# A change to a kernel

A Trainium2 kernel in raw Bass for eight cores. Each change is traced through the code before it is run; then its result is given, and at the end why.

## The inputs

From the reference program:

~~~python
kernel_name = 'mk_seq_postln_d1_jaxref_r8_8a362b'
~~~

The reference program's inputs, by name, type and shape, before any split over the cores:

~~~text
L0_attn_x: float32 [16, 512, 128]
L0_attn_Wq: float32 [128, 128]
L0_attn_bq: float32 [128]
L0_attn_Wk: float32 [128, 128]
L0_attn_bk: float32 [128]
L0_attn_Wv: float32 [128, 128]
L0_attn_bv: float32 [128]
L0_attn_Wo: float32 [128, 128]
L0_attn_bo: float32 [128]
L0_attn_Wks: float32 [128]
L0_attn_bks: float32 []
L0_ffn_gate_w: float32 [8, 128]
L0_ffn_w1: float32 [8, 128, 128]
L0_ffn_w2: float32 [8, 128, 128]
L0_ffn_w3: float32 [8, 128, 128]
L0_ffn_w1s: float32 [1, 128, 128]
L0_ffn_w2s: float32 [1, 128, 128]
L0_ffn_w3s: float32 [1, 128, 128]
~~~

## The kernel

This version passes the check below. Parts that the changes do not touch are left out, as marked.

~~~python
from contextlib import ExitStack
import numpy as np
import concourse.bass as bass
from concourse import mybir
ALU = mybir.AluOpType
ACT = mybir.ActivationFunctionType
F32 = mybir.dt.float32
BF16 = mybir.dt.bfloat16
F32R = mybir.dt.float32r
AX_X = mybir.AxisListType.X
CORES = 8
P = 128
BATCH, T, C = 16, 512, 128
SEQS = BATCH // CORES
HEADS = 16
HS = C // HEADS
KEEP = 64
QB = 64
NBLK = T // QB
NCAND = NBLK - 1
TURNS = SEQS * NBLK
EXPERTS = 8
# ... lines 23 to 30 left out
MASKED = -1e30
KVS = 2 * C + 1
HALVES = 2
SLOTS = HEADS // HALVES
PAIRS = SLOTS // 2
GRP = 4
VW = C + 2 * HS
VRING = 3
KRING = 3
# ... lines 40 to 46 stand in the diff
    r = np.arange(P)[:, None]
    c = np.arange(P)[None, :]
    u = r % QB
    t = {
        "ident": (r == c),
        "before": (r < c),
# ... lines 53 to 58 stand in the diff
        "odd": (r // HS % 2 == np.arange(2)[None, :]),
        "head": (r // HS % SLOTS == np.arange(SLOTS)[None, :]),
    }
    return np.concatenate([np.asarray(t[n], np.float32).reshape(P, w) for n, w in CONST_PARTS], axis=1)
def post_ln_layer(nc, x, x_t, wq_t, bq, w_kvs, b_kvs, wo_t, bo, gate_t, w1, w3, w2, consts, out):
    gate_dram = nc.dram_tensor("gate_dram", (UNITS, EXPERTS, UTOK), F32, kind="Internal").ap()
    with ExitStack() as ctx:
        def sb(name, shape, dt=F32):
            return ctx.enter_context(nc.sbuf_tensor(name, shape, dt))
        def bank(name):
            return ctx.enter_context(nc.psum_tensor(name, [P, 512], F32))
        def sem(name):
            return ctx.enter_context(nc.semaphore(name))
        table = sb("table", [P, sum(w for _, w in CONST_PARTS)])
        at, tables = 0, {}
        for n, w in CONST_PARTS:
            tables[n] = table[:, at:at + w]
            at += w
        ident = tables["ident"]
        ident_bf = sb("ident_bf", [P, P], BF16)
# ... lines 79 to 84 stand in the diff
        wkvs_sb = sb("wkvs_sb", [P, KVS])
        bias_all = sb("bias_all", [P, KVS])
        bias_new = sb("bias_new", [P, KVS])
        wo2 = sb("wo2", [P, 2, C])
        bo_sb = sb("bo_sb", [P, C])
        gate_w = sb("gate_w", [P, EXPERTS])
        w_hi = sb("w_hi", [P, 2, NE, HIDDEN], F32R)
        w_lo = sb("w_lo", [P, 2, NE, HIDDEN], F32R)
# ... lines 93 to 110 stand in the diff
        perm = sb("perm", [P, KEEP])
# ... lines 112 to 118 stand in the diff
        z1 = sb("z1", [P, UNITS, UT, C])
        stats = sb("stats", [P, 2, UT, 6])
        mv = sb("mv", [P, 2, UT, 2])
# ... lines 122 to 139 left out
        gate_b = [sb("gate_b", [P, EXPERTS, UTOK]),
                  qbd_bf[:].rearrange("p s k j q -> p (s k j q)").bitcast(F32).rearrange("p (e t) -> p e t", e=EXPERTS)]
        n_in = 2 * NE * HIDDEN
        arrivals = gate_b[0][:].rearrange("p e t -> p (e t)")
# ... lines 144 to 150 stand in the diff
        y_sb = xn_sb[:].rearrange("p s t c -> p (s t) c").rearrange("p (u j) c -> p u j c", j=UT)
        bank_a = [bank("bank_a0"), bank("bank_a1")]
        bank_b = [bank("bank_b0"), bank("bank_b1")]
# ... lines 154 to 160 stand in the diff
        gate_out = sem("gate_out")
        gate_in = [sem("gate_in0"), sem("gate_in1")]
        y_out = sem("y_out")
        q_done, kv_done, tp_done, count_done = sem("q_done"), sem("kv_done"), sem("tp_done"), sem("count_done")
        a_done, b_done, o_done, y_done = sem("a_done"), sem("b_done"), sem("o_done"), sem("y_done")
        x1t_done, logit_done, gatet_done = sem("x1t_done"), sem("logit_done"), sem("gatet_done")
# ... lines 167 to 173 stand in the diff
        tables_ready, ones_zeroed = sem("tables_ready"), sem("ones_zeroed")
        qbf_ready, qhi_ready, q_lo_done = sem("qbf_ready"), sem("qhi_ready"), sem("q_lo_done")
        kvs_ready, ties_done, beats_ready = sem("kvs_ready"), sem("ties_done"), sem("beats_ready")
        perm_ready, mask_ready, max_ready = sem("perm_ready"), sem("mask_ready"), sem("max_ready")
        rden_done, attn_ready, z1_ready = sem("rden_done"), sem("attn_ready"), sem("z1_ready")
        stats_done, mv_ready, x1_ready = sem("stats_done"), sem("mv_ready"), sem("x1_ready")
# ... lines 180 to 199 stand in the diff
                eng.wait_ge(s, count)
        def turn_of(i):
            return i % SEQS, i // SEQS
        def cand_of(k):
# ... lines 204 to 211 stand in the diff
            half = TILES // UNITS
            return t // half, half * s + t % half
        def mask_of(s, k):
            return mask0[:] if k == 0 else mask[:, s, k - 1, :]
        def banks_of(n):
            return bank_a if n % 2 == 0 else bank_b
# ... lines 218 to 220 left out
        @block.sync
        def _(sp):
            sp.dma_start(xt_sb[:, 0, :], x_t[0]).then_inc(xt_in[0], 16)
# ... lines 224 to 233 stand in the diff
                sp.wait_ge(gate_out, 16 * u + 16)
                if u == 0:
                    sp.wait_ge(w_lo_ready, len(W_PIECES))
                    sp.wait_ge(wo2_ready, 1)
                else:
                    sp.wait_ge(a_done, HALVES * TURNS)
                for part, e in enumerate((slice(0, GATES_FIRST), slice(GATES_FIRST, EXPERTS))):
                    sp.dma_start(gate_b[u][:, e, :].rearrange("p e t -> p (e t)"),
# ... lines 242 to 244 left out
            for u in range(UNITS):
                sp.wait_ge(y_ready, u + 1)
                for s in range(SEQS):
                    sp.dma_start(out[s].rearrange("(t p) c -> p t c", p=P)[:, half * u:half * (u + 1), :],
                                 y_sb[:, u, half * s:half * (s + 1), :]).then_inc(y_out, 16)
            sp.wait_ge(y_out, 16 * UNITS * SEQS)
        @block.gpsimd
# ... lines 252 to 273 stand in the diff
                pool.tensor_copy(
                    vals[:, s, c % VRING].rearrange("p (r w) -> p r w", w=VW)[:, :, 0:C].rearrange(
                        "p r (g m) -> p r g m", g=GRP)[:, :, :, 0:2 * HS],
                    kvs[:, s, c % 2, C:2 * C].rearrange("p (g r i) -> p r g i", g=GRP, r=2)).then_inc(vals_ready, 1)
            def weigh(i):
                pool.wait_ge(exp_done, HALVES * i + 2)
                e = probs[0:QB, i % 2]
                pool.tensor_tensor(e, e, tables["times"][0:QB, :].unsqueeze(1).to_broadcast([QB, HEADS, QB]),
                                   ALU.mult).then_inc(weighted, 1)
            def inverse_deviation(u, sets, moments_ready, added, ready):
                pool.wait_ge(moments_ready, u + 1)
                pool.tensor_tensor(var[:, sets], mv[:, sets, :, 1], eps[:], ALU.add).then_inc(added, 1)
                pool.wait_ge(added, u + 1)
                pool.tensor_tensor(rstd[:, sets], var[:, sets], minus_half[:], ALU.pow).then_inc(ready, 1)
            def scale_x(n):
# ... lines 289 to 293 left out
                wait(pool, x_lo_ready[n % 2], n // 2)
                pool.tensor_tensor(x_of(n), x1t[:, u, :], gate_b[u][:, ORDER[e], :], ALU.mult).then_inc(xe_ready, 1)
            def lower_x(n):
                pool.wait_ge(x_hi_ready, n + 1)
                pool.tensor_tensor(x_lo[:, n % 2, :], x_of(n), x_hi[:, n % 2, :], ALU.subtract).then_inc(x_lo_ready[n % 2], 1)
# ... lines 299 to 322 stand in the diff
                if 0 <= i - W_LO_AT < len(W_PIECES):
                    w, of = W_PIECES[i - W_LO_AT]
                    pool.wait_ge(w_hi_ready, i - W_LO_AT + 1)
                    pool.tensor_tensor(w_lo[:, w, of, :], w_in[:, w, of, :], w_hi[:, w, of, :], ALU.subtract).then_inc(w_lo_ready, 1)
# ... lines 327 to 338 left out
        def _(pe):
            def mm(out_, lhs, rhs, start=True, stop=True):
                return pe.matmul(out_, lhs, rhs, start=start, stop=stop, skip_group_check=True)
            m_read = [q_lo_done, 0]
            def use_bank_m(reader, count_after):
                wait(pe, *m_read)
                m_read[:] = reader, count_after
            def queries(s):
                pe.wait_ge(xt_in[s], 16)
                use_bank_m(q_lo_done, s + 1)
                mm(bank_m[:], wq_sb[:], xt_sb[:, s, :]).then_inc(q_done, 1)
            def project(s, c):
                if c == 1:
                    pe.wait_ge(xt_in[s], 16)
                    mm(bank_kv[s][:, 0:KVS], xt_sb[:, s, 0:P], wkvs_sb[:]).then_inc(kv_done, 1)
                    return
                pe.wait_ge(mask_ready, nth(s, c - 1))
                mm(bank_kv[s][KEEP:P, 0:KVS], xt_sb[:, s, QB * c:QB * (c + 1)], wkvs_sb[:])
                pe.wait_ge(perm_ready, nth(s, c - 1))
                mm(bank_kv[s][0:KEEP, 0:KVS], perm[:], kvs[:, s, (c - 1) % 2, :]).then_inc(kv_done, 1)
# ... lines 359 to 365 stand in the diff
                mm(bank_kv[s][:, 3 * P:4 * P], seen_bf[:], beats[:], stop=False)
                mm(bank_kv[s][:, 3 * P:4 * P], ident_bf[:], future_bf[:], start=False).then_inc(count_done, 1)
# ... lines 368 to 402 stand in the diff
                s, k = turn_of(i)
                c = cand_of(k)
                wait(pe, attn_ready, i)
                pe.wait_ge(vals_ready, nth(s, c))
                pe.wait_ge(exp_done, HALVES * i + 2)
                if k == 0:
                    pe.wait_ge(weighted, s + 1)
                for col in range(2):
                    for r in range(2):
                        for g in range(GRP):
                            rows = slice(32 * g, 32 * g + 32)
                            lhs = ones_pair[:, r, :] if col else vals[:, s, c % VRING, C * r + 32 * g:C * r + 32 * g + 32]
                            h = 4 * g + 2 * r
                            last = mm(bank_o[rows, P * col:P * (col + 1)], lhs,
                                      probs[:, i % 2, h:h + 2, :].rearrange("p h q -> p (h q)"),
                                      start=col == 0 and r == 0, stop=r == 1)
                last.then_inc(o_done, 1)
            def project_out(s, t):
                n = nth_tile(s, t)
                pe.wait_ge(attn_ready, SEQS * (2 * t + 1) + s + 1)
# ... lines 423 to 425 left out
                for h in range(2):
                    last = mm(bank_m[:, 0:C], attn[:, s, h].rearrange("p k q -> p (k q)"), wo2[:, h, :],
                              start=h == 0, stop=h == 1)
                last.then_inc(y_done, 1)
            def turn_x1(u):
                pe.wait_ge(x1_ready, u + 1)
                use_bank_m(x1t_ready, u + 1)
                for t in range(UT):
                    last = pe.transpose(bank_m[:, t * P:(t + 1) * P], x1[:, u, t, :], ident)
                last.then_inc(x1t_done, 1)
            def gate_logits(u):
                use_bank_m(lsub_ready, u + 1)
                for t in range(UT):
                    last = mm(bank_m[:, EXPERTS * t:EXPERTS * (t + 1)], x1t[:, u, t * P:(t + 1) * P], gate_w[:])
                last.then_inc(logit_done, 1)
            def turn_gates(u):
                pe.wait_ge(gate_ready, u + 1)
                use_bank_m(gate_rows_ready, u + 1)
                for t in range(UT):
                    last = pe.transpose(bank_m[0:EXPERTS, t * P:(t + 1) * P], gate[:, t, :], ident)
                last.then_inc(gatet_done, 1)
            def up(n):
                e = ORDER[n % NE]
                if n == 0:
                    pe.wait_ge(max_ready, HALVES * TURNS)
                    pe.wait_ge(w_lo_ready, len(W_PIECES))
                elif n == 1:
                    pe.wait_ge(exp_done, HALVES * TURNS)
# ... lines 454 to 456 left out
                hi, lo = x_hi[:, n % 2, :], x_lo[:, n % 2, :]
                for w, (bank_, done) in enumerate(zip(banks_of(n), (g_done, u_done))):
                    mm(bank_[:], w_hi[:, w, e, :], hi, stop=False)
                    mm(bank_[:], w_hi[:, w, e, :], lo, start=False, stop=False)
                    mm(bank_[:], w_lo[:, w, e, :], hi, start=False).then_inc(done, 1)
            def down(n):
                u, e = n // NE, n % NE
# ... lines 464 to 470 stand in the diff
                if e == NE - 1:
                    last.then_inc(ffn_done, 1)
            pe.wait_ge(wq_in, 16 * N_WQ)
            queries(0)
            pe.wait_ge(wkvs_in, 16)
            for s in range(SEQS):
# ... lines 477 to 479 left out
            pe.wait_ge(tables_ready, 1)
            for i in range(TURNS + 2):
                s, k = turn_of(i)
                s1, k1 = turn_of(i - 1)
# ... lines 484 to 487 left out
                if i == 0:
                    queries(1)
                if i == 14:
                    turn_gates(0)
                if i < TURNS and k < NCAND:
                    count(s, k + 1)
                if 1 <= i <= TURNS:
                    logits_b(i - 1)
                if i >= 4 and turn_of(i - 4)[1] % 2 == 1:
                    project_out(turn_of(i - 4)[0], turn_of(i - 4)[1] // 2)
                if i < TURNS and k + 2 <= NCAND:
                    project(s, k + 2)
                if i == 0:
                    turn(1, 1)
                if i >= TURNS:
                    up(i - TURNS)
                if i == 12:
                    turn_x1(0)
                if i == 13:
                    gate_logits(0)
# ... lines 508 to 522 left out
        @block.scalar
        def _(act):
# ... lines 525 to 559 stand in the diff
                               bank_b[g][:], ACT.Exp, scale=SCALE).then_inc(exp_done, 1)
            def copy_x1t(u):
                act.wait_ge(x1t_done, u + 1)
                act.wait_ge(kv_done, nth(SEQS - 1, NCAND))
                act.activation(x1t[:, u], bank_m[:], ACT.Copy).then_inc(x1t_ready, 1)
# ... lines 565 to 567 left out
            def copy_gates(u):
                act.wait_ge(gatet_done, u + 1)
                wait(act, gate_out, 16 * u)
# ... lines 571 to 577 stand in the diff
                else:
                    act.wait_ge(x1t_ready, n // NE + 1)
                act.activation(x_hi[:, n % 2, :], x_of(n), ACT.Copy).then_inc(x_hi_ready, 1)
            def tanh(n):
                act.wait_ge(g_done, n + 1)
                if n < 2:
                    act.wait_ge(o_done, TURNS - 1)
                wait(act, hid_ready, n - 1)
                act.activation(tanh_g[:, n % 2], banks_of(n)[0][:], ACT.Tanh, scale=0.5).then_inc(tanh_done, 1)
            for s in range(SEQS):
                queries(s)
                keys(s, 1)
            for i in range(TURNS + 1):
                if 1 <= i and turn_of(i - 1)[1] + 2 <= NCAND:
# ... lines 592 to 605 stand in the diff
                    w, of = W_PIECES[i - W_HI_AT]
                    act.wait_ge(weights_in, 16 * N_WEIGHTS)
                    act.activation(w_hi[:, w, of, :], w_in[:, w, of, :], ACT.Copy).then_inc(w_hi_ready, 1)
# ... lines 609 to 623 left out
                    copy_gates(1)
        @block.vector
# ... lines 626 to 631 stand in the diff
            dve.wait_ge(table_in, 16)
            dve.tensor_copy(ident_bf[:], ident)
# ... lines 634 to 655 stand in the diff
                own = kvs[:, s, c % 2, 2 * C:KVS]
# ... lines 657 to 686 stand in the diff
                dve.reciprocal(rden[:].rearrange("p h q -> p (h q)"), bank_o[:, P:2 * P]).then_inc(rden_done, 1)
                dve.wait_ge(rden_done, i + 1)
                if k >= 2 and k % 2 == 0:
                    dve.wait_ge(y_done, nth_tile(s, k // 2 - 1))
                dve.tensor_tensor(attn[:, s, :, k % 2, :], bank_o[:, 0:P].rearrange("p (h q) -> p h q", h=2), rden[:],
                                  ALU.mult).then_inc(attn_ready, 1)
            def residual(s, t):
# ... lines 694 to 698 left out
                dve.tensor_tensor(z1[:, u, j, :], bank_m[:, 0:C], xn_sb[:, s, t, :], ALU.add).then_inc(z1_ready, 1)
            def moments(u, sets, z, summed, ready):
# ... lines 701 to 703 left out
                for t in range(UT):
                    last = dve.bn_aggr(mv[:, sets, t, :], stats[:, sets, t, :])
                last.then_inc(ready, 1)
# ... lines 707 to 709 left out
            def norm1(u):
                dve.wait_ge(rstd_ready, u + 1)
                for t in range(UT):
                    last = dve.tensor_scalar(x1[:, u, t, :], z1[:, u, t, :], mv[:, 0, t, 0:1], rstd[:, 0, t:t + 1],
                                             ALU.subtract, ALU.mult)
                last.then_inc(x1_ready, 1)
            def norm2_moments(u):
                dve.wait_ge(ffn_done, u + 1)
                dve.tensor_tensor(z2[:, u], bank_kv[u][:].rearrange("p (t c) -> p t c", c=C), x1[:, u], ALU.add).then_inc(z2_ready, 1)
                dve.wait_ge(z2_ready, u + 1)
                moments(u, 1, z2[:, u], stats2_done, mv2_ready)
            def norm2(u):
                dve.wait_ge(rstd2_ready, u + 1)
                for t in range(UT):
                    last = dve.tensor_scalar(y_sb[:, u, t, :], z2[:, u, t, :], mv[:, 1, t, 0:1], rstd[:, 1, t:t + 1],
                                             ALU.subtract, ALU.mult)
                last.then_inc(y_ready, 1)
# ... lines 727 to 729 left out
            def gates_shift(u):
                logits = bank_m[:, 0:UT * EXPERTS].rearrange("p (t e) -> p t e", e=EXPERTS)
                dve.wait_ge(logit_done, u + 1)
                dve.tensor_reduce(lmax[:], logits, AX_X, ALU.max).then_inc(gate_step, 1)
                dve.wait_ge(gate_step, GATE_STEPS * u + 1)
                dve.tensor_tensor(lsub[:], logits, lmax[:].unsqueeze(2).to_broadcast(over_e),
                                  ALU.subtract).then_inc(lsub_ready, 1)
# ... lines 737 to 741 left out
            def gates_softmax(u):
# ... lines 743 to 749 left out
                gate_chain(u, dve.tensor_tensor(ee, ee, tables["lower8"].unsqueeze(1).to_broadcast(
                    [P, UT, EXPERTS ** 2]), ALU.mult), 6)
            def gates_choose(u):
                other, own = pairs_of_scores()
                gate_chain(u, dve.tensor_tensor(better[:], other, own, ALU.is_gt), 7)
                gate_chain(u, dve.tensor_tensor(better[:], better[:], equal[:], ALU.add), 8)
                gate_chain(u, dve.tensor_reduce(rank8[:], better[:], AX_X, ALU.add), 9)
# ... lines 757 to 764 stand in the diff
                gated = tanh_g[:, n % 2]
                bank_of_g, bank_of_u = banks_of(n)
                dve.scalar_tensor_tensor(gated, gated, 1.0, bank_of_g[:], ALU.add, ALU.mult).then_inc(gated_done, 1)
                dve.wait_ge(u_done, n + 1)
                dve.wait_ge(gated_done, n + 1)
                dve.scalar_tensor_tensor(hid[:, n % 2, :], gated, 0.5, bank_of_u[:], ALU.mult, ALU.mult).then_inc(hid_ready, 1)
# ... lines 771 to 808 stand in the diff
                    last.then_inc(wo2_ready, 1)
                if i == 11:
# ... lines 811 to 872 left out
~~~

## The check

Each version is built for the chip and then run in the instruction-level simulator with its race detector on. The run must end, and the outputs must be finite and agree with the reference within bounds. A version can fail by a data race, a semaphore race, a deadlock, NaN or inf, wrong values, a read of memory that it has not written, or a refusal by the build. The simulator fills memory that was never written with NaN and refuses most reads of bytes that still belong to an earlier tile. The race detector takes semaphore waits and drains, with what follows from them, as order. Queue order serves between TensorE's matmuls and transposes, except in the row-tile case below; on another engine it does not order a compute instruction's write after an earlier compute instruction's read, whatever the distance. It also counts as data races, when nothing orders them, two engines on one PSUM bank and 32-partition quadrant, reads included; two matmuls from different row tiles of one tiling mode into one bank and quadrant; and two Pool instructions in which different Q7 cores both read or both write the same 16 partitions, the cores being counted from each operand's start partition. A wait on an engine's compute instruction covers its earlier compute instructions. Most reads of SBUF or PSUM bytes last written under another tensor's name are refused, padding included.

## Change 1, to the kernel above

~~~diff
--- before.py
+++ after.py
@@ -40,7 +40,8 @@
 SHARED = EXPERTS
 ORDER = [SHARED] + list(range(EXPERTS))
 N_UP = UNITS * NE
-CONST_PARTS = [("ident", P), ("before", P), ("seen", P), ("future", P), ("future0", P),
+BIG = -MASKED
+CONST_PARTS = [("ident", P), ("before", P), ("seen", P), ("future", P), ("future0", P), ("minus_same", P),
                ("slot", KEEP), ("times", QB), ("lower8", EXPERTS * EXPERTS), ("head", SLOTS),
                ("odd", 2)]
 def shape_constants():
@@ -53,6 +54,7 @@
         "seen": (r < KEEP) | (r - KEEP <= c % QB),
         "future": KEEP * (c - KEEP > u),
         "future0": (c > u),
+        "minus_same": -1 * (u == c % QB),
         "slot": np.broadcast_to(P - 1 - np.arange(KEEP), (P, KEEP)),
         "times": np.where(np.arange(QB)[None, :] == r, KEEP - np.arange(QB)[None, :], 1),
         "lower8": np.broadcast_to(np.tril(np.ones((EXPERTS, EXPERTS)), -1).reshape(1, -1), (P, EXPERTS ** 2)),
@@ -79,6 +81,8 @@
         negid_bf = sb("negid_bf", [P, P], BF16)
         seen_bf = sb("seen_bf", [P, P], BF16)
         future_bf = sb("future_bf", [P, P], BF16)
+        minus_same_bf = sb("minus_same_bf", [P, P], BF16)
+        too_many = sb("too_many", [P, 1])
         ones_pair = sb("ones_pair", [P, 2, 32])
         wq_sb = sb("wq_sb", [P, C])
         bq_sb = sb("bq_sb", [P, 1])
@@ -93,18 +97,15 @@
         w2_sb = sb("w2_sb", [P, NE, C])
         xt_sb = sb("xt_sb", [P, SEQS, T])
         xn_sb = sb("xn_sb", [P, SEQS, TILES, C])
-        q_hi = sb("q_hi", [P, SEQS, T], F32R)
-        q_lo = sb("q_lo", [P, SEQS, T], F32R)
+        q_hl = sb("q_hl", [P, SEQS, NBLK, 2, QB], F32R)
         q_bf = sb("q_bf", [P, SEQS, T], BF16)
-        qbd_hi = sb("qbd_hi", [P, SEQS, NBLK, SLOTS, QB], F32R)
-        qbd_lo = sb("qbd_lo", [P, SEQS, NBLK, SLOTS, QB], F32R)
+        qbd_hl = sb("qbd_hl", [P, SEQS, NBLK, 2, SLOTS, QB], F32R)
         qbd_bf = sb("qbd_bf", [P, SEQS, NBLK, SLOTS, QB], BF16)
         kvs = sb("kvs", [P, SEQS, 2, KVS])
         vals = sb("vals", [P, SEQS, VRING, 2 * VW])
-        kt = sb("kt", [P, HALVES, P])
-        kt_hi = sb("kt_hi", [P, SEQS, KRING, HALVES, P], F32R)
-        kt_lo = sb("kt_lo", [P, SEQS, KRING, HALVES, P], F32R)
-        kt_bf = sb("kt_bf", [P, SEQS, KRING, HALVES, P], BF16)
+        kt_hi = sb("kt_hi", [P, SEQS, KRING, P], F32R)
+        kt_lo = sb("kt_lo", [P, SEQS, KRING, P], F32R)
+        kt_bf = sb("kt_bf", [P, SEQS, KRING, P], BF16)
         ties = sb("ties", [P, P])
         beats = sb("beats", [P, P], BF16)
         wins = sb("wins", [P, 1])
@@ -112,7 +113,7 @@
         mask0 = sb("mask0", [P, P], BF16)
         mask = sb("mask", [P, SEQS, NCAND, P], BF16)
         rowmax = sb("rowmax", [P, 2, HALVES, PAIRS])
-        maxmask = sb("maxmask", [P, HALVES, PAIRS, P], BF16)
+        maxmask = sb("maxmask", [P, 2, HALVES, PAIRS, P], BF16)
         probs = sb("probs", [P, 2, HEADS, QB])
         rden = sb("rden", [P, 2, QB])
         attn = sb("attn", [P, SEQS, 2, 2, QB])
@@ -144,7 +145,8 @@
         w_in = arrivals[:, 0:n_in].rearrange("p (w e h) -> p w e h", w=2, e=NE)
         wo_in = arrivals[:, n_in:n_in + C]
         xe = sb("xe", [P, 2, UTOK])
-        x_hi, x_lo = q_hi, q_lo
+        halves_of_x = q_hl[:].rearrange("p s k v q -> p s (k v q)").rearrange("p s (w t) -> p s w t", w=2)
+        x_hi, x_lo = halves_of_x[:, :, 0, :], halves_of_x[:, :, 1, :]
         tanh_g = probs[:, 0].rearrange("p h q -> p (h q)").rearrange("p (b t) -> p b t", t=UTOK)
         hid = probs[:, 1].rearrange("p h q -> p (h q)").rearrange("p (b t) -> p b t", t=UTOK)
         z2 = z1
@@ -154,7 +156,8 @@
         bank_kv = [bank("bank_kv0"), bank("bank_kv1")]
         bank_o = bank("bank_o")
         bank_m = bank("bank_m")
-        wq_in, wkvs_in, bias_in = sem("wq_in"), sem("wkvs_in"), sem("bias_in")
+        wq_in, wkvs_in, bias_in, late_bias_in = sem("wq_in"), sem("wkvs_in"), sem("bias_in"), sem("late_bias_in")
+        spread_bf_in, spread_hl_in = [sem("spread_bf_in0"), sem("spread_bf_in1")], [sem("spread_hl_in0"), sem("spread_hl_in1")]
         table_in, weights_in = sem("table_in"), sem("weights_in")
         xt_in = [sem(f"xt_in{s}") for s in range(SEQS)]
         xn_in = sem("xn_in")
@@ -167,7 +170,7 @@
         g_done, u_done, ffn_done = sem("g_done"), sem("u_done"), sem("ffn_done")
         q_ready, kt_ready, exp_done = sem("q_ready"), sem("kt_ready"), sem("exp_done")
         qlo_ready, maxmask_ready = sem("qlo_ready"), sem("maxmask_ready")
-        dve_maxmask_ready = sem("dve_maxmask_ready")
+        qbd_zeroed = sem("qbd_zeroed")
         x1t_ready, lexp_ready, gate_rows_ready = sem("x1t_ready"), sem("lexp_ready"), sem("gate_rows_ready")
         tanh_done, x_hi_ready, w_hi_ready = sem("tanh_done"), sem("x_hi_ready"), sem("w_hi_ready")
         wo2_ready = sem("wo2_ready")
@@ -180,20 +183,20 @@
         gate_step, lsub_ready, gate_ready = sem("gate_step"), sem("lsub_ready"), sem("gate_ready")
         gated_done, hid_ready, x_lo_ready = sem("gated_done"), sem("hid_ready"), [sem("x_lo_ready0"), sem("x_lo_ready1")]
         z2_ready, stats2_done, mv2_ready, y_ready = sem("z2_ready"), sem("stats2_done"), sem("mv2_ready"), sem("y_ready")
-        half_set, vals_zeroed, kt_zeroed = sem("half_set"), sem("vals_zeroed"), sem("kt_zeroed")
-        kt_lo_ready, vals_ready = sem("kt_lo_ready"), sem("vals_ready")
+        half_set, vals_zeroed = sem("half_set"), sem("vals_zeroed")
+        kt_lo_ready, kt_hi_ready, vals_ready = sem("kt_lo_ready"), sem("kt_hi_ready"), sem("vals_ready")
         weighted, res_ready, w_lo_ready = sem("weighted"), sem("res_ready"), sem("w_lo_ready")
         var_done, rstd_ready = sem("var_done"), sem("rstd_ready")
         var2_done, rstd2_ready, xe_ready = sem("var2_done"), sem("rstd2_ready"), sem("xe_ready")
-        N_WQ, N_WEIGHTS = 2, 7
+        N_WQ, N_WEIGHTS = 2, 5
         GATES_FIRST = 2
         HALF_ROWS = [slice(P // HALVES * g, P // HALVES * (g + 1)) for g in range(HALVES)]
-        ACT_PAIRS = [PAIRS, PAIRS - 2]
         FIRST = 2
-        N_SPREADS = SEQS * (NBLK - FIRST + 1)
+        SPREAD = 16 * HEADS
+        ZEROING = 3
         W_PIECE = NE // 3
         W_PIECES = [(w, slice(e, e + W_PIECE)) for w in range(2) for e in range(0, NE, W_PIECE)]
-        W_HI_AT, W_LO_AT = 4, 5
+        W_HI_AT, W_LO_AT = 7, 8
         BY_POOL = (6,)
         def wait(eng, s, count):
             if count > 0:
@@ -204,8 +207,8 @@
             return max(k, 1)
         def nth(s, c):
             return SEQS * (c - 1) + s + 1
-        def nth_spread(s, k):
-            return SEQS * max(k - FIRST + 1, 0) + s + 1
+        def head_rows(h):
+            return slice(HS * h, HS * (h + 1))
         def nth_tile(s, t):
             return SEQS * t + s + 1
         def place(s, t):
@@ -224,10 +227,22 @@
             sp.dma_start(wkvs_sb[:], w_kvs).then_inc(wkvs_in, 16)
             sp.dma_start(table[:], consts).then_inc(table_in, 16)
             sp.dma_start(xt_sb[:, 1, :], x_t[1]).then_inc(xt_in[1], 16)
-            for dst, src in [(w_in[:, 0], w1), (w_in[:, 1], w3), (w2_sb[:], w2), (wo_in, wo_t), (gate_w[:], gate_t)]:
-                sp.dma_start(dst, src).then_inc(weights_in, 16)
             for s in range(SEQS):
                 sp.dma_start(xn_sb[:, s], x[s].rearrange("(t p) c -> p t c", p=P)).then_inc(xn_in, 16)
+            sp.wait_ge(qbd_zeroed, ZEROING)
+            for s in range(SEQS):
+                sp.wait_ge(q_ready, s + 1)
+                for h in range(HEADS):
+                    sp.dma_start(qbd_bf[head_rows(h), s, FIRST:NBLK, h % SLOTS, :],
+                                 q_bf[head_rows(h), s, FIRST * QB:T].rearrange("p (k q) -> p k q", q=QB)
+                                 ).then_inc(spread_bf_in[s], 16)
+                sp.wait_ge(q_lo_done, s + 1)
+                for h in range(HEADS):
+                    sp.dma_start(qbd_hl[head_rows(h), s, FIRST:NBLK, :, h % SLOTS, :].rearrange("p k v q -> p (k v) q").bitcast(F32),
+                                 q_hl[head_rows(h), s, FIRST:NBLK].rearrange("p k v q -> p (k v) q").bitcast(F32)
+                                 ).then_inc(spread_hl_in[s], 16)
+            for dst, src in [(wo_in, wo_t), (gate_w[:], gate_t), (w_in[:, 0], w1), (w_in[:, 1], w3), (w2_sb[:], w2)]:
+                sp.dma_start(dst, src).then_inc(weights_in, 16)
             for u in range(UNITS):
                 sp.wait_ge(gate_rows_ready, u + 1)
                 sp.dma_start(gate_dram[u], gate_rows[:]).then_inc(gate_out, 16)
@@ -252,22 +267,30 @@
         def _(pool):
             pool.memset(minus_half[:], -0.5).then_inc(half_set, 1)
             pool.memset(eps[:], EPS).then_inc(half_set, 1)
-            pool.memset(kt_bf[:], 0.0).then_inc(kt_zeroed, 1)
-            pool.memset(kt_hi[:].bitcast(F32), 0.0).then_inc(kt_zeroed, 1)
-            pool.memset(kt[:], 0.0).then_inc(kt_zeroed, 1)
+            pool.memset(too_many[:], -(KEEP - 0.5) * BIG).then_inc(half_set, 1)
             pool.memset(vals[:], 0.0).then_inc(vals_zeroed, 1)
-            pool.wait_ge(half_set, 2)
+            pool.memset(qbd_hl[:, 0, FIRST:NBLK].bitcast(F32), 0.0).then_inc(qbd_zeroed, 1)
+            pool.memset(qbd_hl[:, 1, FIRST:NBLK - 3].bitcast(F32), 0.0).then_inc(qbd_zeroed, 1)
+            pool.wait_ge(half_set, 3)
             pool.wait_ge(vals_zeroed, 1)
-            pool.wait_ge(kt_zeroed, 3)
-            def spread(src, dst, s, blocks, done):
-                shape = [P, blocks.stop - blocks.start, SLOTS, QB]
+            def spread_lo(s):
+                shape = [P, FIRST, SLOTS, QB]
                 pool.tensor_tensor(
-                    dst[:, s, blocks],
-                    src[:, s].rearrange("p (k q) -> p k q", q=QB)[:, blocks].unsqueeze(2).to_broadcast(shape),
-                    tables["head"].unsqueeze(1).unsqueeze(3).to_broadcast(shape), ALU.mult).then_inc(done, 1)
-            def split_keys(s, c):
-                pool.wait_ge(kt_ready, nth(s, c))
-                pool.tensor_tensor(kt_lo[:, s, c % KRING], kt[:], kt_hi[:, s, c % KRING], ALU.subtract).then_inc(kt_lo_ready, 1)
+                    qbd_hl[:, s, 0:FIRST, 1], q_hl[:, s, 0:FIRST, 1].unsqueeze(2).to_broadcast(shape),
+                    tables["head"].unsqueeze(1).unsqueeze(3).to_broadcast(shape), ALU.mult).then_inc(qlo_ready, 1)
+            def chosen(s, c):
+                pool.wait_ge(beats_ready, nth(s, c))
+                wait(pool, kv_done, nth(s, c) - 1 if c > 1 else s)
+                pool.tensor_scalar(perm[:], tables["slot"], wins[:], None, ALU.is_equal).then_inc(perm_ready, 1)
+            def max_less_mask(i):
+                s, k = turn_of(i)
+                if k > 0:
+                    pool.wait_ge(mask_ready, nth(s, k))
+                for g in range(HALVES):
+                    pool.wait_ge(max_ready, HALVES * i + g + 1)
+                    wait(pool, b_done, HALVES * (i - 2) + g + 1 if i > 1 else 0)
+                    pool.tensor_tensor(maxmask[:, i % 2, g], rowmax[:, i % 2, g].unsqueeze(2).to_broadcast([P, PAIRS, P]),
+                                       mask_of(s, k).unsqueeze(1).to_broadcast([P, PAIRS, P]), ALU.add).then_inc(maxmask_ready, 1)
             def spread_values(s, c):
                 pool.wait_ge(kvs_ready, nth(s, c))
                 wait(pool, o_done, SEQS * (c - VRING) + s + 1 if c > VRING else 0)
@@ -299,24 +322,20 @@
             pool.wait_ge(table_in, 16)
             for s in range(SEQS):
                 pool.wait_ge(q_lo_done, s + 1)
-                spread(q_lo, qbd_lo, s, slice(0, FIRST), qlo_ready)
-                split_keys(s, 1)
+                spread_lo(s)
                 spread_values(s, 1)
             for i in range(TURNS + 2):
                 s, k = turn_of(i)
+                if i < TURNS and k < NCAND:
+                    chosen(s, k + 1)
+                if 1 <= i and turn_of(i - 1)[1] + 2 <= NCAND:
+                    spread_values(turn_of(i - 1)[0], turn_of(i - 1)[1] + 2)
                 if i in (1, 2):
                     weigh(i - 1)
-                if 1 <= i and turn_of(i - 1)[1] + 2 <= NCAND:
-                    s1, k1 = turn_of(i - 1)
-                    split_keys(s1, k1 + 2)
-                    spread_values(s1, k1 + 2)
-                if i < TURNS and k + FIRST < NBLK:
-                    blocks = slice(k + FIRST, k + FIRST + 1)
-                    pool.wait_ge(qbf_ready, nth_spread(SEQS - 1, 0))
-                    spread(q_bf, qbd_bf, s, blocks, qbf_ready)
-                    spread(q_lo, qbd_lo, s, blocks, qlo_ready)
+                if i < TURNS:
+                    max_less_mask(i)
                 if i in (3, 4):
-                    pool.wait_ge(weights_in, 16 * N_WEIGHTS)
+                    pool.wait_ge(late_bias_in, 32)
                     pool.wait_ge(xn_in, 16 * SEQS)
                     pool.tensor_tensor(xn_sb[:, i - 3], xn_sb[:, i - 3], bo_sb[:].unsqueeze(1).to_broadcast([P, TILES, C]),
                                        ALU.add).then_inc(res_ready, 1)
@@ -359,7 +378,7 @@
             def turn(s, c):
                 pe.wait_ge(kvs_ready, nth(s, c))
                 pe.transpose(bank_kv[s][:, 3 * P:4 * P], kvs[:, s, c % 2, 2 * C:KVS].to_broadcast([P, P]), ident)
-                use_bank_m(kt_ready, nth(s, c))
+                use_bank_m(kt_lo_ready, nth(s, c))
                 pe.transpose(bank_m[:, 0:P], kvs[:, s, c % 2, 0:C], ident).then_inc(tp_done, 1)
             def count(s, c):
                 pe.wait_ge(beats_ready, nth(s, c))
@@ -368,35 +387,47 @@
             def logits_a(i):
                 s, k = turn_of(i)
                 c = cand_of(k)
-                pe.wait_ge(qbf_ready, nth_spread(s, k))
+                if k < FIRST:
+                    pe.wait_ge(qbf_ready, s + 1)
+                else:
+                    pe.wait_ge(spread_bf_in[s], SPREAD)
                 pe.wait_ge(kt_ready, nth(s, c))
                 if k > 0:
                     pe.wait_ge(mask_ready, nth(s, k))
                 for g in range(HALVES):
                     wait(pe, max_ready, HALVES * (i - 1) + g + 1 if i else 0)
-                    mm(bank_a[g][:], ident_bf[:], mask_of(s, k).unsqueeze(1).to_broadcast([P, PAIRS, P]), stop=False)
-                    for p in range(PAIRS):
+                    rows = HALF_ROWS[g]
+                    mm(bank_a[g][:], minus_same_bf[rows, :], mask_of(s, k)[rows, :].unsqueeze(1).to_broadcast([P // HALVES, PAIRS, P]),
+                       stop=False)
+                for p in range(PAIRS):
+                    for g in range(HALVES):
+                        rows = HALF_ROWS[g]
                         last = mm(bank_a[g][:, p * P:(p + 1) * P],
-                                  qbd_bf[:, s, k, 2 * p:2 * p + 2, :].rearrange("p h q -> p (h q)"),
-                                  kt_bf[:, s, c % KRING, g], start=False, stop=p == PAIRS - 1)
-                    last.then_inc(a_done, 1)
+                                  qbd_bf[rows, s, k, 2 * p:2 * p + 2, :].rearrange("p h q -> p (h q)"),
+                                  kt_bf[rows, s, c % KRING, :], start=False, stop=p == PAIRS - 1)
+                        if p == PAIRS - 1:
+                            last.then_inc(a_done, 1)
             def logits_b(i):
                 s, k = turn_of(i)
                 c = cand_of(k)
-                pe.wait_ge(qhi_ready, nth_spread(s, k))
-                pe.wait_ge(qlo_ready, nth_spread(s, k))
+                if k < FIRST:
+                    pe.wait_ge(qhi_ready, s + 1)
+                    pe.wait_ge(qlo_ready, s + 1)
+                else:
+                    pe.wait_ge(spread_hl_in[s], SPREAD)
                 pe.wait_ge(kt_lo_ready, nth(s, c))
+                for n, (k_, v) in enumerate(((kt_hi, 0), (kt_hi, 1), (kt_lo, 0))):
+                    for g in range(HALVES):
+                        if n == 0:
+                            wait(pe, exp_done, HALVES * (i - 1) + g + 1 if i else 0)
+                        rows = HALF_ROWS[g]
+                        mm(bank_b[g][:], k_[rows, s, c % KRING, :], qbd_hl[rows, s, k, v].rearrange("p h q -> p (h q)"),
+                           start=n == 0, stop=False)
                 for g in range(HALVES):
-                    wait(pe, exp_done, HALVES * (i - 1) + g + 1 if i else 0)
-                    for n, (k_, q_) in enumerate(((kt_hi, qbd_hi), (kt_hi, qbd_lo), (kt_lo, qbd_hi))):
-                        mm(bank_b[g][:], k_[:, s, c % KRING, g], q_[:, s, k].rearrange("p h q -> p (h q)"),
-                           start=n == 0, stop=False)
                     pe.wait_ge(maxmask_ready, HALVES * i + g + 1)
-                    if g == 1:
-                        pe.wait_ge(dve_maxmask_ready, i + 1)
                     for p in range(PAIRS):
                         last = mm(bank_b[g][:, p * P:(p + 1) * P],
-                                  maxmask[:, g, p], negid_bf[:],
+                                  maxmask[:, i % 2, g, p], negid_bf[:],
                                   start=False, stop=p == PAIRS - 1)
                     last.then_inc(b_done, 1)
             def values(i):
@@ -464,7 +495,7 @@
                 pe.wait_ge(hid_ready, n + 1)
                 if e == 0:
                     pe.wait_ge(mask_ready, nth(SEQS - 1, NCAND))
-                    pe.wait_ge(kt_ready, nth(SEQS - 1, NCAND))
+                    pe.wait_ge(kt_lo_ready, nth(SEQS - 1, NCAND))
                 for t in range(UT):
                     last = mm(bank_kv[u][:, t * C:(t + 1) * C], hid[:, n % 2, t * P:(t + 1) * P], w2_sb[:, ORDER[e], :],
                               start=e == 0 and t == 0, stop=e == NE - 1)
@@ -525,35 +556,26 @@
             act.dma_start(wq_sb[:], wq_t).then_inc(wq_in, 16)
             act.dma_start(bq_sb[:], bq).then_inc(wq_in, 16)
             act.dma_start(bias_all[:], b_kvs.to_broadcast([P, KVS])).then_inc(bias_in, 16)
-            act.dma_start(bias_new[KEEP:P, :], b_kvs.to_broadcast([P - KEEP, KVS])).then_inc(weights_in, 16)
-            act.dma_start(bo_sb[:], bo.to_broadcast([P, C])).then_inc(weights_in, 16)
-            act.wait_ge(half_set, 2)
+            act.dma_start(bias_new[KEEP:P, :], b_kvs.to_broadcast([P - KEEP, KVS])).then_inc(late_bias_in, 16)
+            act.dma_start(bo_sb[:], bo.to_broadcast([P, C])).then_inc(late_bias_in, 16)
+            act.wait_ge(half_set, 3)
             act.activation(warm[:], eps[:], ACT.Exp)
             act.wait_ge(wq_in, 16 * N_WQ)
             def queries(s):
                 act.wait_ge(q_done, s + 1)
                 act.activation(q_bf[:, s], bank_m[:], ACT.Identity, bias=bq_sb[:])
-                act.activation(q_hi[:, s], bank_m[:], ACT.Identity, bias=bq_sb[:]).then_inc(q_ready, 1)
+                act.activation(q_hl[:, s, :, 0, :], bank_m[:].rearrange("p (k q) -> p k q", q=QB), ACT.Identity,
+                               bias=bq_sb[:]).then_inc(q_ready, 1)
             def keys(s, c):
                 act.wait_ge(tp_done, nth(s, c))
-                wait(act, kt_lo_ready, nth(s, c) - 1)
                 if c > KRING:
                     act.wait_ge(b_done, HALVES * (SEQS * (c - KRING) + s + 1))
-                if (s, c) == (0, 1):
-                    act.wait_ge(kt_zeroed, 3)
-                for g, rows in enumerate(HALF_ROWS):
-                    act.activation(kt_bf[rows, s, c % KRING, g], bank_m[rows, 0:P], ACT.Copy)
-                    act.activation(kt_hi[rows, s, c % KRING, g], bank_m[rows, 0:P], ACT.Copy)
-                    last = act.activation(kt[rows, g], bank_m[rows, 0:P], ACT.Copy)
-                last.then_inc(kt_ready, 1)
-            def max_less_mask(i, g):
-                s, k = turn_of(i)
-                act.wait_ge(max_ready, HALVES * i + g + 1)
-                wait(act, b_done, HALVES * (i - 1) + g + 1 if i else 0)
-                for p in range(ACT_PAIRS[g]):
-                    last = act.activation(maxmask[:, g, p], mask_of(s, k), ACT.Identity,
-                                          bias=rowmax[:, i % 2, g, p:p + 1], scale=-1.0)
-                last.then_inc(maxmask_ready, 1)
+                act.activation(kt_hi[:, s, c % KRING, :], bank_m[:, 0:P], ACT.Copy).then_inc(kt_hi_ready, 1)
+                act.activation(kt_bf[:, s, c % KRING, :], bank_m[:, 0:P], ACT.Copy).then_inc(kt_ready, 1)
+            def masks(s, c):
+                act.wait_ge(count_done, nth(s, c))
+                act.activation(mask[:, s, c - 1, :], bank_kv[s][:, 3 * P:4 * P], ACT.Relu, bias=too_many[:],
+                               scale=BIG).then_inc(mask_ready, 1)
             def exps(i, g):
                 act.wait_ge(b_done, HALVES * i + g + 1)
                 act.activation(probs[:, i % 2, SLOTS * g:SLOTS * (g + 1)].rearrange("p h q -> p (h q)"),
@@ -571,7 +593,10 @@
                 act.activation(gate_rows[:], bank_m[0:EXPERTS, :], ACT.Copy).then_inc(gate_rows_ready, 1)
             def upper_x(n):
                 if n < 2:
-                    act.wait_ge(qhi_ready, N_SPREADS)
+                    act.wait_ge(qhi_ready, SEQS)
+                    act.wait_ge(qlo_ready, SEQS)
+                    act.wait_ge(spread_hl_in[n], SPREAD)
+                    act.wait_ge(b_done, HALVES * SEQS * FIRST)
                 wait(act, u_done, n - 1)
                 if n % NE:
                     act.wait_ge(xe_ready, n - n // NE)
@@ -592,14 +617,13 @@
                     keys(turn_of(i - 1)[0], turn_of(i - 1)[1] + 2)
                 if i == 14:
                     copy_gates(0)
+                if i < TURNS and turn_of(i)[1] < NCAND:
+                    masks(turn_of(i)[0], turn_of(i)[1] + 1)
                 for g in range(HALVES):
                     if i >= 1:
                         exps(i - 1, g)
                 if i == 13:
                     exp_gates(0)
-                for g in range(HALVES):
-                    if i < TURNS:
-                        max_less_mask(i, g)
                 if i == 12:
                     copy_x1t(0)
                 if 0 <= i - W_HI_AT < len(W_PIECES):
@@ -626,6 +650,8 @@
         def _(dve):
             dve.memset(ones_pair[:], 0.0).then_inc(ones_zeroed, 1)
             dve.memset(bias_new[0:KEEP, :], 0.0)
+            dve.memset(qbd_bf[:, :, FIRST:NBLK].rearrange("p s k h q -> p s (k h q)").bitcast(F32), 0.0)
+            dve.memset(qbd_hl[:, 1, NBLK - 3:NBLK].bitcast(F32), 0.0).then_inc(qbd_zeroed, 1)
             dve.wait_ge(ones_zeroed, 1)
             for r in range(2):
                 dve.memset(ones_pair[:, r, 2 * HS * r:2 * HS * (r + 1)], 1.0)
@@ -634,22 +660,32 @@
             dve.tensor_scalar(negid_bf[:], ident, -1.0, None, ALU.mult)
             dve.tensor_copy(seen_bf[:], tables["seen"])
             dve.tensor_copy(future_bf[:], tables["future"])
-            dve.tensor_scalar(mask0[:], tables["future0"], MASKED, None, ALU.mult).then_inc(tables_ready, 1)
-            def spread(src, dst, s, blocks, done):
-                from_ = src[:, s].rearrange("p (k q) -> p k q", q=QB)[:, blocks]
-                shape = [P, blocks.stop - blocks.start, SLOTS, QB]
-                dve.tensor_tensor(dst[:, s, blocks], from_.unsqueeze(2).to_broadcast(shape),
+            dve.tensor_copy(minus_same_bf[:], tables["minus_same"])
+            dve.tensor_scalar(mask0[:], tables["future0"], BIG, None, ALU.mult).then_inc(tables_ready, 1)
+            def spread(from_, to, done):
+                shape = [P, FIRST, SLOTS, QB]
+                dve.tensor_tensor(to, from_.unsqueeze(2).to_broadcast(shape),
                                   tables["head"].unsqueeze(1).unsqueeze(3).to_broadcast(shape), ALU.mult).then_inc(done, 1)
+            def spread_bf(s):
+                spread(q_bf[:, s, 0:FIRST * QB].rearrange("p (k q) -> p k q", q=QB), qbd_bf[:, s, 0:FIRST], qbf_ready)
+            def spread_hi(s):
+                spread(q_hl[:, s, 0:FIRST, 0], qbd_hl[:, s, 0:FIRST, 0], qhi_ready)
             def split_q(s):
                 dve.wait_ge(q_ready, s + 1)
-                dve.scalar_tensor_tensor(q_lo[:, s], bank_m[:], bq_sb[:], q_hi[:, s], ALU.add, ALU.subtract).then_inc(q_lo_done, 1)
+                dve.scalar_tensor_tensor(q_hl[:, s, :, 1, :], bank_m[:].rearrange("p (k q) -> p k q", q=QB), bq_sb[:],
+                                         q_hl[:, s, :, 0, :], ALU.add, ALU.subtract).then_inc(q_lo_done, 1)
+            def split_keys(s, c):
+                dve.wait_ge(kt_hi_ready, nth(s, c))
+                dve.wait_ge(kt_ready, nth(s, c))
+                dve.tensor_tensor(kt_lo[:, s, c % KRING, :], bank_m[:, 0:P], kt_hi[:, s, c % KRING, :],
+                                  ALU.subtract).then_inc(kt_lo_ready, 1)
             def candidates(s, c):
                 dve.wait_ge(kv_done, nth(s, c))
                 if c > 2:
                     dve.wait_ge(vals_ready, nth(s, c - 2))
                 bias = bias_all if c == 1 else bias_new
                 if c == 2 and s == 0:
-                    dve.wait_ge(weights_in, 16 * N_WEIGHTS)
+                    dve.wait_ge(late_bias_in, 32)
                 dve.tensor_tensor(kvs[:, s, c % 2, :], bank_kv[s][:, 0:KVS], bias[:], ALU.add).then_inc(kvs_ready, 1)
             def ranks(s, c):
                 dve.wait_ge(tp_done, nth(s, c))
@@ -657,30 +693,16 @@
                 others = bank_kv[s][:, 3 * P:4 * P]
                 dve.scalar_tensor_tensor(ties[:], others, own, tables["before"], ALU.is_equal, ALU.mult).then_inc(ties_done, 1)
                 dve.wait_ge(ties_done, nth(s, c))
+                if c < NCAND:
+                    wait(dve, perm_ready, nth(s, c) - 1)
                 dve.scalar_tensor_tensor(beats[:], others, own, ties[:], ALU.is_lt, ALU.add,
                                          accum_out=wins[:]).then_inc(beats_ready, 1)
-                if c < NCAND:
-                    dve.wait_ge(beats_ready, nth(s, c))
-                    dve.tensor_scalar(perm[:], tables["slot"], wins[:], None, ALU.is_equal).then_inc(perm_ready, 1)
-            def masks(s, c):
-                dve.wait_ge(count_done, nth(s, c))
-                dve.tensor_scalar(mask[:, s, c - 1, :], bank_kv[s][:, 3 * P:4 * P], KEEP - 0.5, MASKED,
-                                  ALU.is_ge, ALU.mult).then_inc(mask_ready, 1)
             def maxima(i):
                 wait(dve, maxmask_ready, HALVES * (i - 1))
-                wait(dve, dve_maxmask_ready, i - 1)
                 for g in range(HALVES):
                     dve.wait_ge(a_done, HALVES * i + g + 1)
                     dve.tensor_reduce(rowmax[:, i % 2, g], bank_a[g][:].rearrange("p (a j) -> p a j", a=PAIRS),
                                       AX_X, ALU.max).then_inc(max_ready, 1)
-            def max_less_mask(i):
-                s, k = turn_of(i)
-                dve.wait_ge(max_ready, HALVES * (i + 1))
-                wait(dve, b_done, HALVES * i)
-                for p in range(ACT_PAIRS[1], PAIRS):
-                    last = dve.tensor_scalar(maxmask[:, 1, p], mask_of(s, k), -1.0, rowmax[:, i % 2, 1, p:p + 1],
-                                              ALU.mult, ALU.add)
-                last.then_inc(dve_maxmask_ready, 1)
             def normalise(i):
                 s, k = turn_of(i)
                 dve.wait_ge(o_done, i + 1)
@@ -757,8 +779,6 @@
                 dve.scalar_tensor_tensor(gate[:], rank8[:], 1.5, score[:], ALU.is_lt, ALU.mult).then_inc(gate_ready, 1)
             def lower_x(n):
                 dve.wait_ge(x_hi_ready, n + 1)
-                if n < 2:
-                    dve.wait_ge(qlo_ready, N_SPREADS)
                 dve.tensor_tensor(x_lo[:, n % 2, :], x_of(n), x_hi[:, n % 2, :], ALU.subtract).then_inc(x_lo_ready[n % 2], 1)
             def hidden(n):
                 dve.wait_ge(tanh_done, n + 1)
@@ -771,38 +791,36 @@
             dve.wait_ge(bias_in, 16)
             candidates(0, 1)
             split_q(0)
-            spread(q_bf, qbd_bf, 0, slice(0, FIRST), qbf_ready)
+            spread_bf(0)
+            split_keys(0, 1)
             candidates(1, 1)
-            spread(q_hi, qbd_hi, 0, slice(0, FIRST), qhi_ready)
+            spread_hi(0)
             for i in range(TURNS + 2):
                 s, k = turn_of(i)
                 if i < TURNS and k < NCAND:
                     ranks(s, k + 1)
-                if i < TURNS:
-                    maxima(i)
-                if i < TURNS and k < NCAND:
-                    masks(s, k + 1)
-                if i == 12:
-                    norm1(0)
-                if i == 13:
-                    gates_shift(0)
+                if 1 <= i and turn_of(i - 1)[1] + 2 <= NCAND:
+                    split_keys(turn_of(i - 1)[0], turn_of(i - 1)[1] + 2)
                 if i > TURNS:
                     lower_x(2)
                 if i >= 3:
                     normalise(i - 3)
                 if i < TURNS:
-                    max_less_mask(i)
+                    maxima(i)
+                if i == 12:
+                    norm1(0)
+                if i == 13:
+                    gates_shift(0)
                 if i < TURNS and k + 2 <= NCAND:
                     candidates(s, k + 2)
                 if i >= 4 and turn_of(i - 4)[1] % 2 == 1:
                     residual(turn_of(i - 4)[0], turn_of(i - 4)[1] // 2)
                 if i == 0:
                     split_q(1)
-                    spread(q_bf, qbd_bf, 1, slice(0, FIRST), qbf_ready)
-                    spread(q_hi, qbd_hi, 1, slice(0, FIRST), qhi_ready)
-                if i < TURNS and k + FIRST < NBLK:
-                    spread(q_hi, qbd_hi, s, slice(k + FIRST, k + FIRST + 1), qhi_ready)
-                if i == 4:
+                    spread_bf(1)
+                    split_keys(1, 1)
+                    spread_hi(1)
+                if i == 5:
                     dve.wait_ge(weights_in, 16 * N_WEIGHTS)
                     for h in range(2):
                         last = dve.tensor_scalar(wo2[:, h, :], wo_in, tables["odd"][:, h:h + 1], None, ALU.mult)
~~~

### Trace

1. The diff in order, by what it touches.
 - Constants: `BIG`, a `minus_same` column block, tiles `minus_same_bf` and `too_many`.
 - Buffers: `q_hi`/`q_lo` become `q_hl`, `qbd_hi`/`qbd_lo` become `qbd_hl`; `kt` goes, and `kt_hi`, `kt_lo`, `kt_bf` lose the HALVES axis; `maxmask` gets two slots; `x_hi`/`x_lo` become views of `q_hl`.
 - Semaphores: `late_bias_in`, `spread_bf_in`, `spread_hl_in`, `qbd_zeroed`, `kt_hi_ready` come; `dve_maxmask_ready` and `kt_zeroed` go; `N_WEIGHTS` 7 to 5.
 - SP: 16 spread DMAs per kind and sequence, weights after them.
 - Pool: zeroing, `spread_lo`, `chosen` (writes `perm`), `max_less_mask`; `split_keys` leaves.
 - PE: `logits_a` and `logits_b` contract over 64 rows per half.
 - ACT: new `keys`, and `masks` moves here; `max_less_mask` leaves.
 - DVE: zeroing, `split_keys`; `perm`, `masks`, `max_less_mask` leave; the loop is reordered.

2. Space: per partition `q_hl` takes 8 KiB where two tiles took 4 KiB each, and `qbd_hl` takes 64 KiB where two took 32 KiB. The key tiles shrink. Added are 512 B of table, 256 B, 4 B and 2 KiB of `maxmask`. No growth to sum.

3. Mask values. `masks` computes Relu(1e30 * count - 6.35e31). A count of 63 gives 0 and a count of 64 gives 5e29; the largest count is 128 + 64 = 192, giving about 1.3e32, finite. In `logits_a` the product with `minus_same_bf[rows, :]` yields minus the mask at row 64g + m%64, and mask rows repeat modulo 64 because `seen` uses `c % QB` and `future` uses `u`. `max_less_mask` adds the mask, and `negid_bf` subtracts the sum. The signs agree.

4. Row tiles. Do two row tiles meet in one bank? `HALF_ROWS[0]` goes only to `bank_a[0]` and `bank_b[0]`, `HALF_ROWS[1]` only to the other pair. The full-height `maxmask` matmuls are of another tiling mode and overlap both halves' rows. The Trainium skill's PSUM page warns of different row tiles of one mode in one bank and quadrant; the banks here are split by `g`.

5. Spreads. Head h has partitions 8h to 8h+7 and slot h%8, the same as the `head` table. (k v) merges because k steps 1024 elements and v steps 512. Each semaphore receives 16 DMAs of 16, 256 = `SPREAD`. Zeroing: Pool adds 2 and DVE 1 to `qbd_zeroed`, making `ZEROING` = 3, and DVE's increment covers its earlier `qbd_bf` memset. Sources wait on `q_ready` and `q_lo_done`. Ordered.

6. `bank_m` among readers. `split_keys` waits `kt_hi_ready` and `kt_ready`, so DVE reads after both ACT copies; `use_bank_m(kt_lo_ready, ...)` makes the next PE write follow. For (0,1), DVE has already issued `candidates(0, 1)` and `split_q(0)`, which are what `turn(0, 1)` needs. That start is sound.

7. The moved `perm` at the first trip. Who produces `perm_ready` = 1, and after what? Previously DVE did so inside `ranks`. Now Pool's `chosen(0, 1)` does, in loop trip i = 0. Pool's lines before that loop are
 `for s in range(SEQS): pool.wait_ge(q_lo_done, s + 1)`, so at s = 1 Pool needs `q_lo_done` >= 2.
 The second increment comes from DVE's `split_q(1)`, under `if i == 0` of DVE trip 0. In that trip DVE issues `ranks(0, 1)`, `maxima(0)`, then `candidates(0, 2)`, and only then `split_q(1)`.
 `candidates(0, 2)` starts with `dve.wait_ge(kv_done, nth(s, c))`, nth(0, 2) = 2*1+0+1 = 3. The two `project(s, 1)` calls give 2; the third increment is the last matmul of `project(0, 2)`.
 `project(0, 2)` holds `pe.wait_ge(perm_ready, nth(s, c - 1))`, value 1.
 So Pool waits for DVE, DVE for PE, PE for Pool. Does something else raise one of these? `perm_ready` is incremented only in `chosen`, and `q_lo_done` only in `split_q`, whose calls are `split_q(0)` before the loop and `split_q(1)` in it. The cycle stands.

8. The moved `masks` at the same trip. `project(0, 2)` first executes `pe.wait_ge(mask_ready, nth(s, c - 1))`, value 1. `mask_ready` now comes from ACT's `masks(0, 1)`, in ACT trip 0. Before that loop ACT runs `queries(s)` and `keys(s, 1)` for s = 0 and s = 1. `keys(1, 1)` waits `tp_done` >= nth(1, 1) = 2. The second increment belongs to `turn(1, 1)`, which PE issues under `if i == 0` directly after `project(s, k + 2)`.
 So PE stands in `project(0, 2)` waiting on ACT, and ACT stands in `keys(1, 1)` waiting for the later `turn(1, 1)`. This is a second cycle that needs neither Pool nor DVE. PE does not reorder matmuls: the TensorE page of the Trainium skill says they start and complete in program order, and only weight loads are pulled ahead.
 Lines 477 to 479 and 484 to 487 are left out. The printed `turn(1, 1)` stands after the projection, and `tp_done` counts in `nth` order, so the verdict uses the printed call.

9. Is PE able to reach that wait? `logits_a(0)` needs `qbf_ready` 1 from `spread_bf(0)`, `kt_ready` 1 from `keys(0, 1)`, and `mask0`, all produced in the prologues. `queries(1)` needs `kt_lo_ready` 1, met by `split_keys(0, 1)`. `count(0, 1)` needs `beats_ready` 1, given by `ranks(0, 1)`, whose `perm_ready` wait is skipped at count 0. PE then arrives at `project(0, 2)` and stops at `mask_ready`.

10. Remaining places, briefly. `bias_new` waits `late_bias_in` 32, both DMAs. `weights_in` is 16*5 for the five SP DMAs, and these follow a wait for `q_ready` 2, which `queries(1)` on ACT supplies before the stall. `upper_x` waits for the spreads that read `q_hl` before overwriting it. Nothing in the prologue shows an unordered pair that would be reported earlier.

11. Weighing. Two wait cycles lie in the first turn, on every schedule, since each follows from queue order and exact semaphore counts. Moving `perm` and `masks` to Pool and ACT put them behind prologues that need work queued after `candidates(0, 2)` and `project(0, 2)`. The forecast is that the run stalls in turn 0 with PE at `mask_ready` >= 1, before any output is written.

Verdict before the run: it deadlocks (chance of passing: 4 in 100).

### Result

The version deadlocked.

~~~text
DeadlockException: Deadlock detected!
simulate(): machine quiescent with 38 timeline(s) still parked — deadlock:
  core 0 I-111: parked on SemWait { wait: SyncWait { sync_type: semaphore, id: 148, ant_name: Some("q_lo_done"), wait_mode: sem_ge_imm, wait_value: Some(2), wait_reg: None }, receive_overhead_ns: 0 }
  core 0 I-168: parked on SemWait { wait: SyncWait { sync_type: semaphore, id: 148, ant_name: Some("q_lo_done"), wait_mode: sem_ge_imm, wait_value: Some(2), wait_reg: None }, receive_overhead_ns: 35 }
  core 0 I-1775: parked on SemWait { wait: SyncWait { sync_type: semaphore, id: 119, ant_name: Some("tp_done"), wait_mode: sem_ge_imm, wait_value: Some(2), wait_reg: None }, receive_overhead_ns: 8 }
[cut]
~~~

## Trying a fix

Steps 7 and 8 found it: I-111 and I-168 park on `q_lo_done` 2, the third printed timeline on `tp_done` 2; the message is cut. Repair: `split_q(1)` before `candidates(0, 2)`, `turn(1, 1)` before `project(0, 2)`. The moves also left `ranks(1, 7)` without waits for turn 12's readers.

~~~diff
--- before.py
+++ after.py
@@ -527,8 +527,8 @@
                 if i >= 4 and turn_of(i - 4)[1] % 2 == 1:
                     project_out(turn_of(i - 4)[0], turn_of(i - 4)[1] // 2)
+                if i == 0:
+                    turn(1, 1)
                 if i < TURNS and k + 2 <= NCAND:
                     project(s, k + 2)
-                if i == 0:
-                    turn(1, 1)
                 if i >= TURNS:
                     up(i - TURNS)
@@ -690,10 +690,10 @@
             def ranks(s, c):
                 dve.wait_ge(tp_done, nth(s, c))
+                wait(dve, count_done, nth(s, c) - 1)
+                wait(dve, perm_ready, nth(s, c) - 1)
                 own = kvs[:, s, c % 2, 2 * C:KVS]
                 others = bank_kv[s][:, 3 * P:4 * P]
                 dve.scalar_tensor_tensor(ties[:], others, own, tables["before"], ALU.is_equal, ALU.mult).then_inc(ties_done, 1)
                 dve.wait_ge(ties_done, nth(s, c))
-                if c < NCAND:
-                    wait(dve, perm_ready, nth(s, c) - 1)
                 dve.scalar_tensor_tensor(beats[:], others, own, ties[:], ALU.is_lt, ALU.add,
                                          accum_out=wins[:]).then_inc(beats_ready, 1)
@@ -812,8 +812,4 @@
                 if i == 13:
                     gates_shift(0)
-                if i < TURNS and k + 2 <= NCAND:
-                    candidates(s, k + 2)
-                if i >= 4 and turn_of(i - 4)[1] % 2 == 1:
-                    residual(turn_of(i - 4)[0], turn_of(i - 4)[1] // 2)
                 if i == 0:
                     split_q(1)
@@ -821,4 +817,8 @@
                     split_keys(1, 1)
                     spread_hi(1)
+                if i < TURNS and k + 2 <= NCAND:
+                    candidates(s, k + 2)
+                if i >= 4 and turn_of(i - 4)[1] % 2 == 1:
+                    residual(turn_of(i - 4)[0], turn_of(i - 4)[1] // 2)
                 if i == 5:
                     dve.wait_ge(weights_in, 16 * N_WEIGHTS)
~~~

`split_q(1)` needs only `queries(1)`, and then `turn(1, 1)` needs only `q_lo_done` 2, so Pool and ACT leave their prologues and supply `perm_ready` 1 and `mask_ready` 1. In `ranks` the waits for `count_done` and `perm_ready` less one name the previous turn and protect `ties`, `beats` and `wins`; no cycle follows. The risk is a race the deadlock hid, perhaps across the new row tiles or in left-out lines. Chance of passing: 66 in 100.

The patched version passed the check.

The run confirms that both cycles are gone; it was not run on a chip. The patch cures them; no run tested the two `ranks` waits alone, and their need rests partly on left-out DVE lines. "needs only `q_lo_done` 2" is false: `turn` also waits for `kvs_ready` 2, already met. `chosen(s, 7)` still makes a `perm` that no projection uses.

## Why change 1 failed

A queue stops at an unmet wait, and the order of the waits in each queue is in the code. Before the change DVE made both `perm` and the mask ahead of `candidates(0, 2)`, so the prologue waits of Pool and ACT closed no cycle. A chip would hang too; the Trainium skill's page on hangs lists unsatisfiable semaphore waits as a cause.

The trace in hindsight. Steps 7 and 8 decided it, and both hold. Step 10 leaves out that the weight DMAs also follow SP's `sp.wait_ge(q_lo_done, s + 1)` at 2, which is never met here, so SP parks as well. Step 3 calls 192 the largest count, which is false: the diagonal of `beats` is 0, so a column adds at most 127 and the count stays at or below 191. The value is finite either way.

The two `project(s, 1)` calls in step 7 and the prologue turn behind step 9 rest on left-out lines. The trace did not test what DVE lost when `masks` took its `count_done` wait to ACT. The patched version puts such a wait back at the head of `ranks`; whether `beats` or `wins` would race in turn 13 without it was not run.

To carry over. When a producer moves to another engine's queue, list every wait queued ahead of it there, the prologue included, and check that none needs work that can be issued only after the value arrives, whether by its consumer or by an engine that waits on that consumer.
